# Re-staggering the tail pipeline's stage order over the four token tiles and regrouping the third layernorm

A Trainium2 kernel in raw Bass, reviewed for correctness before it was run.

## The reference

~~~python
import numpy as np
import jax
import jax.numpy as jnp
def _softmax(x, axis=-1):
    return jax.nn.softmax(x, axis=axis)
def _gelu(x):
    return jax.nn.gelu(x, approximate=True)
def _silu(x):
    return jax.nn.silu(x)
def _sigmoid(x):
    return jax.nn.sigmoid(x)
def _layernorm(x, axis=-1, eps=1e-05):
    m = jnp.mean(x, axis=axis, keepdims=True)
    v = jnp.var(x, axis=axis, keepdims=True)
    return (x - m) / jnp.sqrt(v + eps)
def _scatter_add(tgt, idx, src, axis=0):
    return tgt.at[idx].add(src)
def _segment_sum(src, seg, n):
    return jax.ops.segment_sum(src, seg, n)
kernel_name = 'mk_perceiver_d1_seqx_r4_0f7a23'
def setup_inputs(seed: int=0):
    np.random.seed(seed)
    _w = jnp.asarray
    def _rec_inputs():
        import jax
        import jax.numpy as jnp
        _rk = jax.random.key(seed)
        x = -0.0002928 + 1 * jax.random.normal(jax.random.fold_in(_rk, 1), (8, 64, 256), jnp.float32)
        _lenS = 64 - jax.random.randint(jax.random.fold_in(_rk, 7), (8,), 0, max(1, 64 // 4) + 1, jnp.int32)
        _lenS2 = 1601 - jax.random.randint(jax.random.fold_in(_rk, 8), (8,), 0, max(1, 1601 // 4) + 1, jnp.int32)
        _ctx_1024P = jax.random.normal(jax.random.fold_in(_rk, 11), (8, 16, 256), jnp.float32)
        _ctx_1024c = jax.random.dirichlet(jax.random.fold_in(_rk, 511), 0.3 * jnp.ones((16,), jnp.float32), (8, 1601))
        _ctx_1024t = jnp.einsum('bsk,bkd->bsd', _ctx_1024c, _ctx_1024P)
        _ctx_1024t = _ctx_1024t * jax.lax.rsqrt(jnp.mean(jnp.square(_ctx_1024t)) + 1e-12) * 0.953939
        ctx_1024 = 4.13588e-05 + 0.999923 * (_ctx_1024t + 0.3 * jax.random.normal(jax.random.fold_in(_rk, 611), (8, 1601, 256), jnp.float32))
        _validS = jnp.arange(64)[None, :] < _lenS[:, None]
        _validS2 = jnp.arange(1601)[None, :] < _lenS2[:, None]
        _causal = jnp.tril(jnp.ones((64, 64), dtype=bool))
        mask_BxSxS2_bf0 = jnp.logical_not(jnp.ones((8, 64, 1601), dtype=bool))
        return (x, ctx_1024, mask_BxSxS2_bf0)
    x, ctx_1024, mask_BxSxS2_bf0 = _rec_inputs()
    def _L0_xattn_setup():
        import jax, jax.numpy as jnp
        import numpy as np
        HIDDEN = 256
        HEADS = 16
        D_K = HIDDEN // HEADS
        B, LQ, LKV = (4, 256, 512)
        NEG_INF = -1e+18
        key = jax.random.key(seed)
        ks = jax.random.split(key, 12)
        s = 1.0 / np.sqrt(HIDDEN)
        return {'tgt': jax.random.normal(ks[0], (B, LQ, HIDDEN), jnp.float32), 'memory': jax.random.normal(ks[1], (B, LKV, HIDDEN), jnp.float32), 'mask': jnp.zeros((B, LQ, LKV), dtype=bool), 'Wq': jax.random.normal(ks[2], (HIDDEN, HIDDEN), jnp.float32) * s, 'bq': jnp.zeros((HIDDEN,), jnp.float32), 'Wk': jax.random.normal(ks[3], (HIDDEN, HIDDEN), jnp.float32) * s, 'bk': jnp.zeros((HIDDEN,), jnp.float32), 'Wv': jax.random.normal(ks[4], (HIDDEN, HIDDEN), jnp.float32) * s, 'bv': jnp.zeros((HIDDEN,), jnp.float32), 'Wo': jax.random.normal(ks[5], (HIDDEN, HIDDEN), jnp.float32) * s, 'bo': jnp.zeros((HIDDEN,), jnp.float32)}
    _L0_xattn_all = _L0_xattn_setup()
    _L0_xattn_in = {k: v for k, v in _L0_xattn_all.items() if k in ('Wq', 'bq', 'Wk', 'bk', 'Wv', 'bv', 'Wo', 'bo')}
    del _L0_xattn_all
    def _L0_attn_setup():
        import jax, jax.numpy as jnp
        import numpy as np
        E = 256
        H = 16
        D = E // H
        def _mha(x, Wq, bq, Wk, bk, Wv, bv, Wo, bo):
            q = jnp.einsum('bse,hde->bhsd', x, Wq) + bq[None, :, None, :]
            k = jnp.einsum('bse,hde->bhsd', x, Wk) + bk[None, :, None, :]
            v = jnp.einsum('bse,hde->bhsd', x, Wv) + bv[None, :, None, :]
            scores = jnp.einsum('bhsd,bhtd->bhst', q, k) / jnp.sqrt(jnp.asarray(D, x.dtype))
            w = jax.nn.softmax(scores, axis=-1)
            o = jnp.einsum('bhst,bhtd->bhsd', w, v)
            B, _, S, _ = o.shape
            o = jnp.transpose(o, (0, 2, 1, 3)).reshape(B, S, H * D)
            return o @ Wo.T + bo
        key = jax.random.key(seed)
        ks = jax.random.split(key, 9)
        s = 0.02
        return {'hidden_state': jax.random.normal(ks[0], (4, 256, E), jnp.float32), 'Wq': jax.random.normal(ks[1], (H, D, E), jnp.float32) * s, 'bq': jax.random.normal(ks[2], (H, D), jnp.float32) * s, 'Wk': jax.random.normal(ks[3], (H, D, E), jnp.float32) * s, 'bk': jax.random.normal(ks[4], (H, D), jnp.float32) * s, 'Wv': jax.random.normal(ks[5], (H, D, E), jnp.float32) * s, 'bv': jax.random.normal(ks[6], (H, D), jnp.float32) * s, 'Wo': jax.random.normal(ks[7], (E, E), jnp.float32) * s, 'bo': jax.random.normal(ks[8], (E,), jnp.float32) * s}
    _L0_attn_all = _L0_attn_setup()
    _L0_attn_in = {k: v for k, v in _L0_attn_all.items() if k in ('Wq', 'bq', 'Wk', 'bk', 'Wv', 'bv', 'Wo', 'bo')}
    del _L0_attn_all
    def _L0_ffn_setup():
        import jax, jax.numpy as jnp
        import numpy as np
        DIM = 256
        def _reference_tuple_inner(x, W_r, W_k, W_v, mu_r, mu_k):
            B, T, C = x.shape
            x_prev = jnp.concatenate([jnp.zeros((B, 1, C), x.dtype), x[:, :-1, :]], axis=1)
            xr = mu_r * x + (1.0 - mu_r) * x_prev
            xk = mu_k * x + (1.0 - mu_k) * x_prev
            r = jax.nn.sigmoid(jnp.einsum('btc,dc->btd', xr, W_r))
            k = jnp.einsum('btc,dc->btd', xk, W_k)
            k_act = jnp.square(jax.nn.relu(k))
            out = r * jnp.einsum('btc,dc->btd', k_act, W_v)
            new_state = x[:, -1, :]
            return (out, new_state)
        key = jax.random.key(seed)
        ks = jax.random.split(key, 6)
        B, T, C = (8, 512, DIM)
        x = jax.random.normal(ks[0], (B, T, C), dtype=jnp.float32)
        s = 1.0 / np.sqrt(C)
        W_r = jax.random.uniform(ks[1], (C, C), jnp.float32, -s, s)
        W_k = jax.random.uniform(ks[2], (C, C), jnp.float32, -s, s)
        W_v = jax.random.uniform(ks[3], (C, C), jnp.float32, -s, s)
        mu_r = jax.random.uniform(ks[4], (C,), jnp.float32)
        mu_k = jax.random.uniform(ks[5], (C,), jnp.float32)
        return {'x': x, 'W_r': W_r, 'W_k': W_k, 'W_v': W_v, 'mu_r': mu_r, 'mu_k': mu_k}
    _L0_ffn_all = _L0_ffn_setup()
    _L0_ffn_in = {k: v for k, v in _L0_ffn_all.items() if k in ('W_r', 'W_k', 'W_v', 'mu_r', 'mu_k')}
    del _L0_ffn_all
    return {'x': x, 'ctx_1024': ctx_1024, 'mask_BxSxS2_bf0': mask_BxSxS2_bf0, 'L0_xattn_Wq': _L0_xattn_in['Wq'], 'L0_xattn_bq': _L0_xattn_in['bq'], 'L0_xattn_Wk': _L0_xattn_in['Wk'], 'L0_xattn_bk': _L0_xattn_in['bk'], 'L0_xattn_Wv': _L0_xattn_in['Wv'], 'L0_xattn_bv': _L0_xattn_in['bv'], 'L0_xattn_Wo': _L0_xattn_in['Wo'], 'L0_xattn_bo': _L0_xattn_in['bo'], 'L0_attn_Wq': _L0_attn_in['Wq'], 'L0_attn_bq': _L0_attn_in['bq'], 'L0_attn_Wk': _L0_attn_in['Wk'], 'L0_attn_bk': _L0_attn_in['bk'], 'L0_attn_Wv': _L0_attn_in['Wv'], 'L0_attn_bv': _L0_attn_in['bv'], 'L0_attn_Wo': _L0_attn_in['Wo'], 'L0_attn_bo': _L0_attn_in['bo'], 'L0_ffn_W_r': _L0_ffn_in['W_r'], 'L0_ffn_W_k': _L0_ffn_in['W_k'], 'L0_ffn_W_v': _L0_ffn_in['W_v'], 'L0_ffn_mu_r': _L0_ffn_in['mu_r'], 'L0_ffn_mu_k': _L0_ffn_in['mu_k']}
def reference(x, ctx_1024, mask_BxSxS2_bf0, L0_xattn_Wq, L0_xattn_bq, L0_xattn_Wk, L0_xattn_bk, L0_xattn_Wv, L0_xattn_bv, L0_xattn_Wo, L0_xattn_bo, L0_attn_Wq, L0_attn_bq, L0_attn_Wk, L0_attn_bk, L0_attn_Wv, L0_attn_bv, L0_attn_Wo, L0_attn_bo, L0_ffn_W_r, L0_ffn_W_k, L0_ffn_W_v, L0_ffn_mu_r, L0_ffn_mu_k):
    import jax
    import jax.numpy as jnp
    def _L0_xattn_ref(tgt, memory, mask, Wq, bq, Wk, bk, Wv, bv, Wo, bo):
        import jax, jax.numpy as jnp
        import numpy as np
        HIDDEN = 256
        HEADS = 16
        D_K = HIDDEN // HEADS
        B, LQ, LKV = (4, 256, 512)
        NEG_INF = -1e+18
        b = tgt.shape[0]
        def heads(x):
            return x.reshape(b, -1, HEADS, D_K).transpose(0, 2, 1, 3)
        q = heads(tgt @ Wq + bq) / jnp.sqrt(jnp.asarray(D_K, tgt.dtype))
        k = heads(memory @ Wk + bk)
        v = heads(memory @ Wv + bv)
        scores = jnp.einsum('bhqd,bhkd->bhqk', q, k)
        scores = jnp.where(mask[:, None, :, :], NEG_INF, scores)
        attn = jax.nn.softmax(scores, axis=-1)
        ctx = jnp.einsum('bhqk,bhkd->bhqd', attn, v)
        ctx = ctx.transpose(0, 2, 1, 3).reshape(b, -1, HIDDEN)
        return ctx @ Wo + bo
    def _L0_attn_ref(hidden_state, Wq, bq, Wk, bk, Wv, bv, Wo, bo):
        import jax, jax.numpy as jnp
        import numpy as np
        E = 256
        H = 16
        D = E // H
        def _mha(x, Wq, bq, Wk, bk, Wv, bv, Wo, bo):
            q = jnp.einsum('bse,hde->bhsd', x, Wq) + bq[None, :, None, :]
            k = jnp.einsum('bse,hde->bhsd', x, Wk) + bk[None, :, None, :]
            v = jnp.einsum('bse,hde->bhsd', x, Wv) + bv[None, :, None, :]
            scores = jnp.einsum('bhsd,bhtd->bhst', q, k) / jnp.sqrt(jnp.asarray(D, x.dtype))
            w = jax.nn.softmax(scores, axis=-1)
            o = jnp.einsum('bhst,bhtd->bhsd', w, v)
            B, _, S, _ = o.shape
            o = jnp.transpose(o, (0, 2, 1, 3)).reshape(B, S, H * D)
            return o @ Wo.T + bo
        return _mha(hidden_state, Wq, bq, Wk, bk, Wv, bv, Wo, bo)
    def _L0_ffn_ref(x, W_r, W_k, W_v, mu_r, mu_k):
        import jax, jax.numpy as jnp
        import numpy as np
        DIM = 256
        def _reference_tuple_inner(x, W_r, W_k, W_v, mu_r, mu_k):
            B, T, C = x.shape
            x_prev = jnp.concatenate([jnp.zeros((B, 1, C), x.dtype), x[:, :-1, :]], axis=1)
            xr = mu_r * x + (1.0 - mu_r) * x_prev
            xk = mu_k * x + (1.0 - mu_k) * x_prev
            r = jax.nn.sigmoid(jnp.einsum('btc,dc->btd', xr, W_r))
            k = jnp.einsum('btc,dc->btd', xk, W_k)
            k_act = jnp.square(jax.nn.relu(k))
            out = r * jnp.einsum('btc,dc->btd', k_act, W_v)
            new_state = x[:, -1, :]
            return (out, new_state)
        return _reference_tuple_inner(x, W_r, W_k, W_v, mu_r, mu_k)[0]
    x = x + _L0_xattn_ref(_layernorm(x, axis=-1), ctx_1024, mask_BxSxS2_bf0, L0_xattn_Wq, L0_xattn_bq, L0_xattn_Wk, L0_xattn_bk, L0_xattn_Wv, L0_xattn_bv, L0_xattn_Wo, L0_xattn_bo)
    x = x + _L0_attn_ref(_layernorm(x, axis=-1), L0_attn_Wq, L0_attn_bq, L0_attn_Wk, L0_attn_bk, L0_attn_Wv, L0_attn_bv, L0_attn_Wo, L0_attn_bo)
    x = x + _L0_ffn_ref(_layernorm(x, axis=-1), L0_ffn_W_r, L0_ffn_W_k, L0_ffn_W_v, L0_ffn_mu_r, L0_ffn_mu_k)
    return x
_drawn_inputs = setup_inputs
def setup_inputs(seed=0):
    import zlib
    import numpy as np
    out = dict(_drawn_inputs(seed))
    spreads = {'L0_xattn_bq': (0.0, 0.402),
     'L0_xattn_bk': (0.0, 2.0),
     'L0_xattn_bv': (0.0, 0.1),
     'L0_xattn_bo': (0.0, 0.1)}
    factors = {'L0_attn_Wq': 8.0,
     'L0_attn_bq': 54.113,
     'L0_attn_Wk': 8.0,
     'L0_attn_bk': 64.0,
     'L0_attn_bv': 8.0,
     'L0_attn_bo': 3.35,
     'L0_ffn_W_r': 3.231,
     'L0_ffn_mu_r': 7.728}
    for name, (base, spread) in spreads.items():
        noise = np.random.default_rng([zlib.crc32(name.encode()), seed]).standard_normal(out[name].shape)
        drawn = base * np.exp(spread * noise) if base else spread * noise
        out[name] = jnp.asarray(drawn.astype(out[name].dtype))
    for name, factor in factors.items():
        out[name] = (out[name] * factor).astype(out[name].dtype)
    return out
~~~

## The kernel before

This version passed the check below.

Parts that the change does not touch are left out, as marked.

~~~python
import concourse.bass as bass
from concourse import mybir
from contextlib import ExitStack
F32 = mybir.dt.float32
F32R = mybir.dt.float32r
BF16 = mybir.dt.bfloat16
I32 = mybir.dt.int32
U8 = mybir.dt.uint8
ALU = mybir.AluOpType
ACT = mybir.ActivationFunctionType
AX = mybir.AxisListType
P = 128
C_ID, C_PAIR, C_HEAD, C_SIDE = 0, 128, 160, 168
CONSTS = 176
class Ring:
    def __init__(self, banks, filled, freed, per_batch=0):
        self.banks, self.filled, self.freed = banks, filled, freed
        self.n, self.turns = len(banks), per_batch // len(banks)
    def bank(self, u):
        return self.banks[u % self.n]
    def count(self, u, batch):
        return batch * self.turns + u // self.n if self.turns else u // self.n
    def wait_free(self, eng, u, batch=0):
        if u >= self.n:
            eng.wait_ge(self.freed[u % self.n], self.count(u, batch))
    def wait_filled(self, eng, u, batch=0):
        eng.wait_ge(self.filled[u % self.n], self.count(u, batch) + 1)
    def last_fills(self, us):
        last = {}
        for u in us:
            last[u % self.n] = u
        return [(n, u // self.n + 1) for n, u in last.items()]
    def wait_taken(self, eng, us, batch=0):
        for n, count in self.last_fills(us):
            eng.wait_ge(self.freed[n], batch * self.turns + count if self.turns else count)
def perceiver_layer(
    nc, x, ctx, mask, Wq, bq, Wk, bk, Wv, bv, Wo, bo,
    sWq, sbq, sWk, sbk, sWv, sbv, sWo, sbo, fWr, fWk, fWv, mu_r, mu_k, consts, out,
):
    B, LQ, D = x.shape
    LK = ctx.shape[1]
    H = 16
    DK = D // H
    DH = D // P
    G = H // 2
    PAIR = 2 * DK
    KT = -(-LK // P)
    KTAIL = LK - (KT - 1) * P
    KPAD = KT * P
    CH = 402
    NCH = 4
    KS = NCH * CH
    T = B * LQ
    TJ = T // P
    LAST = B - 1
    QSCALE = -1.0 / DK ** 0.5
    MASKED = 2.0 ** 60
    PADDED = 2.0 ** 100
    EPS = 1e-5
    RSQRT_SEED = 0x5F3759DF
    assert T % P == 0 and KS >= LK and CH % 2 == 0 and 2 * LQ == P
    PT_TILES = [range(0, 2), range(2, 6), range(6, 10), range(10, 13)]
    LAST_PT = len(PT_TILES) - 1
    NV = NC = (KT + 1) // 2
    NK = DH * NCH
    NW = 7
    def turns_of(*turns):
        return [[(item.rstrip("0123456789"), int(item.lstrip("PVCKWYXQ"))) for item in turn.split()] for turn in turns]
    WORK = turns_of(
        "P0 P1 P2 P3 V0 V1 V2",
        "P0 P1 P2 P3 V3 V4 C0 C1",
        "P0 P1 P2 P3 V5 C2 V6 C3",
        "P0 P1 P2 P3 C4 C5 C6",
        "P0 P1 P2 P3 K0 K1 K2",
        "P0 P1 P2 P3 K3 K4 K5",
        "P0 P1 P2 P3 K6",
        "P0 P1 P2 P3 K7",
    )
    WORK_LAST = turns_of(
        "P0 P1 P2 P3 V0 V1 V2",
        "P0 P1 P2 P3 V3 V4 V5",
        "P0 P1 P2 P3 V6 W0 W1",
        "P0 P1 P2 P3 Y0 Y1 Y2 W2",
        "P0 P1 P2 P3 W3 W4 W5",
        "P0 P1 P2 P3 W6 X0 X1",
        "P0 P1 P2 P3 X2 QK0",
        "P0 P1 P2 P3 QK1 QK2",
    )
    EARLY = TJ - 1
    def uses(work):
        order = [("P", g, n) if kind == "P" else (kind, n) for g in range(G) for kind, n in work[g]]
        return {item: n for n, item in enumerate(order)}
    USE, USE_LAST = uses(WORK), uses(WORK_LAST)
    PER = len(USE)
    PIECES = [range(0, 4), range(4, 8), range(8, 12), range(12, KT)]
    XQ = {item: n for n, item in enumerate([("X", 0), ("X", 1), ("Q", 0), ("Q", 1)])}
    FIRST = [("C", n) for n in range(NC)] + [("K", n) for n in range(NK)]
    FUSE = {item: n for n, item in enumerate(FIRST)}
    BASE = len(FIRST)
    STAGES = ["Y", "X", "QK", "V", "S0", "S1", "T0", "T1", "O", "OT", "Y2", "X3", "F", "FV"]
    SKEW = [0, 0, 2, 2]
    NORM_TILES = [range(0, 2), range(2, 3), range(3, 4)]
    TAIL = sorted(((n, j) for n in range(len(STAGES)) for j in range(TJ) if j >= EARLY or n >= 3),
                  key=lambda nj: (nj[0] + SKEW[nj[1]], nj[1]))
    TAIL = [(STAGES[n], j) for n, j in TAIL]
    TUSE = {item: n for n, item in enumerate(TAIL)}
    with ExitStack() as stack:
        def sb(name, shape, dt):
            return stack.enter_context(nc.sbuf_tensor(name, shape, dt))
        def sem(name):
            return stack.enter_context(nc.semaphore(name))
        context = sb("context", [P, KT, D], F32)
        ctxT_hi = sb("ctxT_hi", [P, DH, KPAD], F32R)
        ctxT_lo = sb("ctxT_lo", [P, DH, KPAD], F32R)
        keysT = sb("keysT", [P, 2, DH, KS], F32)
        k_stack = sb("k_stack", [3 * PAIR, G, KS], F32R)
        q_stack = sb("q_stack", [3 * PAIR, G, P], F32R)
        probs = sb("probs", [P, 2, KPAD], F32)
        probsT = sb("probsT", [P, 4, KT, P], F32)
        values = sb("values", [P, KT, D], F32)
        mask_b = sb("mask_b", [P, LK], U8)
        mask_add = sb("mask_add", [P, KS], BF16)
        wk_hi = sb("wk_hi", [P, DH, D], F32R)
        wk_lo = sb("wk_lo", [P, DH, D], F32R)
        wv_hi = sb("wv_hi", [P, DH, D], F32R)
        wv_lo = sb("wv_lo", [P, DH, D], F32R)
        wo = sb("wo", [P, DH, D], F32)
        attnT = sb("attnT", [P, DH, T], F32)
        xres = sb("xres", [P, TJ, D], F32)
        cst = sb("cst", [P, CONSTS], F32)
        cols = sb("cols", [P, 2, DH], F32)
        q_scale = sb("q_scale", [P, 2], F32)
        q_bias = sb("q_bias", [P, DH, 2], F32)
        bv_row = sb("bv_row", [P, 2, D], F32)
        bo_row = sb("bo_row", [P, D], F32)
        xmin = sb("xmin", [P, 2], F32)
        psums = sb("psums", [P, G], F32)
        precip = sb("precip", [P, 4], F32)
        pair_recip = sb("pair_recip", [P, 4, PAIR], F32)
        recipT = sb("recipT", [P, P], F32)
        prod = sb("prod", [P, 2, LQ], F32)
        stats = sb("stats", [P, TJ, 6], F32)
        mv = sb("mv", [P, TJ, 2], F32)
        rstd = sb("rstd", [P, TJ], F32)
        newton = sb("newton", [P, 5, TJ], F32)
        newton_bits = sb("newton_bits", [P, 1, TJ], I32)
        sbv_col = sb("sbv_col", [P, 3, DH], F32)
        sbo_row = sb("sbo_row", [P, D], F32)
        mus = sb("mus", [P, 2, 2, DH], F32)
        ident = cst[:, C_ID:C_ID + P]
        pair_mask = cst[:, C_PAIR:C_PAIR + PAIR]
        head_mask = cst[:, C_HEAD:C_HEAD + H // DH]
        side_mask = cst[:, C_SIDE:C_SIDE + 2]
        flat_pT = probsT[:, :, :, :].rearrange("p a b c -> p (a b c)")
        flat_p = probs[:, :, :].rearrange("p a b -> p (a b)")
        flat_v = values[:, :, :].rearrange("p a b -> p (a b)")
        flat_c = context[:, :, :].rearrange("p a b -> p (a b)")
        flat_k = keysT[:, :, :, :].rearrange("p a b c -> p (a b c)")
        def part(flat, at, *shape):
            size = 1
            for s in shape:
                size *= s
            v = flat[:, at:at + size]
            if len(shape) == 2:
                return v.rearrange("p (a b) -> p a b", b=shape[1])
            if len(shape) == 3:
                return v.rearrange("p (a b c) -> p a b c", b=shape[1], c=shape[2])
            return v.rearrange("p (a b c d) -> p a b c d", b=shape[1], c=shape[2], d=shape[3])
        xn = part(flat_p, 0, TJ, D)
        xnT = part(flat_p, TJ * D, DH, T)
        w_raw = part(flat_v, 0, 3, DH, D)
        q_pair = part(flat_pT, 2560, DH, B, 2, LQ)
        q_pair_hi = part(flat_c, 0, DH, B, 2, LQ)
        q_pair_lo = part(flat_pT, 4608, DH, B, 2, LQ)
        Q_LO_TILE = 4608 // (KT * P)
        score_banks = stack.enter_context(nc.psum_tensor("score_banks", [P, NCH, 512], F32))
        ring_banks = [stack.enter_context(nc.psum_tensor(f"ring{n}", [P, 512], F32)) for n in range(3)]
        pv_bank = stack.enter_context(nc.psum_tensor("pv_bank", [P, 512], F32))
        q_dram = nc.dram_tensor("q_pairs", (2, B, DH, P, P), F32, kind="Internal").ap()
        x_loaded = sem("x_loaded")
        w_loaded = [sem(f"w_loaded{n}") for n in range(3)]
        piece_loaded = [sem(f"piece_loaded{n}") for n in range(len(PIECES))]
        bias_loaded = sem("bias_loaded")
        small_loaded = sem("small_loaded")
        context_loaded = sem("context_loaded")
        mask_loaded = sem("mask_loaded")
        q_hi_stored = sem("q_hi_stored")
        q_lo_stored = sem("q_lo_stored")
        q0_stored = sem("q0_stored")
        q_first_loaded = sem("q_first_loaded")
        q_second_loaded = sem("q_second_loaded")
        stacked = [sem(f"stacked{g}") for g in range(G)]
        tail_w_loaded = sem("tail_w_loaded")
        out_stored = sem("out_stored")
        dve_step = sem("dve_step")
        act_step = sem("act_step")
        pads_ready = sem("pads_ready")
        xn_ready = sem("xn_ready")
        q_scale_ready = sem("q_scale_ready")
        q_pair_ready = sem("q_pair_ready")
        q_hi_ready = sem("q_hi_ready")
        q_lo_ready = sem("q_lo_ready")
        bo_added = sem("bo_added")
        w_hi_ready = sem("w_hi_ready")
        wk_ready = sem("wk_ready")
        wv_ready = sem("wv_ready")
        hi_ready = sem("hi_ready")
        mask_ready = sem("mask_ready")
        scores_ready = sem("scores_ready")
        masked_ready = sem("masked_ready")
        probs_ready = sem("probs_ready")
        recip_step = sem("recip_step")
        pair_recip_ready = sem("pair_recip_ready")
        pv_ready = sem("pv_ready")
        prod_ready = sem("prod_ready")
        pv_free = sem("pv_free")
        ring = Ring(ring_banks, [sem(f"filled{n}") for n in range(3)], [sem(f"freed{n}") for n in range(3)], PER)
        xq = Ring([score_banks[:, n, :] for n in range(NCH)], [sem(f"xq_filled{n}") for n in range(4)], [sem(f"xq_freed{n}") for n in range(4)])
        tail_banks = [score_banks[:, n, :] for n in range(NCH)] + [r[:, :] for r in ring_banks] + [pv_bank[:, :]]
        tring = Ring(tail_banks, [sem(f"tfilled{n}") for n in range(8)], [sem(f"tfreed{n}") for n in range(8)])
        assert PER % 3 == 0
        def use(item, last=False):
            return BASE + (USE_LAST if last else USE)[item]
        w_nat = part(flat_k, 0, NW, DH, D)
        wT6 = part(flat_c, 0, 6, DH, D)
        wT1 = sb("wT1", [P, DH, D], F32)
        def wT(n):
            return wT6[:, n] if n < 6 else wT1
        W_Q, W_K, W_V, W_O, W_FR, W_FK, W_FV = range(NW)
        HH = H // DH
        VW = DK + 1
        at_k = NW * DH * D
        xn2 = part(flat_k, at_k, TJ, D)
        xnT2 = part(flat_k, at_k + TJ * D, TJ, DH, P)
        q2T = part(flat_k, 0, TJ, DH, P)
        k2T = part(flat_k, TJ * D, TJ, DH, P)
        xrT = part(flat_k, 2 * TJ * D, TJ, DH, P)
        xkT = part(flat_p, TJ * 2 * D, TJ, DH, P)
        k2_diag = part(flat_pT, 0, 2 * DH * 2, HH, LQ)
        p2T = part(flat_pT, 2 * DH * 2 * HH * LQ, 2 * DH, 4, P)
        p2 = part(flat_p, 0, 2 * DH, HH, LQ)
        v2 = part(flat_v, 0, TJ * 2, G, 2 * VW)
        o2 = part(flat_v, TJ * 2 * G * 2 * VW, TJ, D)
        kaT, gate = xnT2, xn2
        xn2_ready = sem("xn2_ready")
        diag_ready = [sem("diag_ready0"), sem("diag_ready1")]
        ones_ready = sem("ones_ready")
        bias_added = sem("bias_added")
        p2_ready = [sem("p2_ready0"), sem("p2_ready1")]
        xn3_ready = sem("xn3_ready")
        scaled_ready = sem("scaled_ready")
        relu_ready = sem("relu_ready")
        ka_ready = sem("ka_ready")
        sum_ready = sem("sum_ready")
        def wait_qk(eng, j):
            if j < EARLY:
                ring.wait_taken(eng, [use(("QK", j), True)], LAST)
            else:
                tring.wait_taken(eng, [TUSE["QK", j]])
        max2 = sb("max2", [P, TJ, DH, HH], F32)
        recip2 = sb("recip2", [P, TJ, H], F32)
        def load_context(eng, b):
            src = ctx[b] if type(b) is int else \
                ctx.rearrange("b s d -> (b s d)")[bass.ds(b, LK * D)].rearrange("(s d) -> s d", d=D)
            eng.dma_start(context[:, 0:KT - 1, :],
                          src[0:(KT - 1) * P, :].rearrange("(t p) d -> p t d", p=P)).then_inc(context_loaded, 16)
            eng.dma_start(context[0:KTAIL, KT - 1, :], src[(KT - 1) * P:LK, :]).then_inc(context_loaded, 16)
        def stackings(g, b):
            return (b + 1) * 48 + (48 if g == 1 else 0)
        SMALL = 16 * 10
        PADS = 3
        block = stack.enter_context(nc.Block())
        @block.sync
        def _(sp):
            sp.dma_start(xres[:, :, :], x.rearrange("(j b) q d -> (b q) j d", b=2)).then_inc(x_loaded, 16)
            sp.dma_start(cst[:, :], consts).then_inc(x_loaded, 16)
            def load_mask(b):
                for h2 in range(2):
                    src = mask[b] if type(b) is int else \
                        mask.rearrange("b q s -> (b q s)")[bass.ds(b, LQ * LK)].rearrange("(q s) -> q s", s=LK)
                    sp.dma_start(mask_b[h2 * LQ:(h2 + 1) * LQ, :], src).then_inc(mask_loaded, 16)
            def load_q(b, second, pairs=range(4), loaded=None):
                for n, which in enumerate((0, 1, 0)):
                    src = q_dram[which, b, second] if type(b) is int else \
                        q_dram.rearrange("w b h r c -> (w b h r c)")[bass.ds(b + (which * B * DH + second) * P * P, P * P)]\
                        .rearrange("(r c) -> r c", c=P)
                    g = second * 4 + pairs[0]
                    sp.dma_start(q_stack[n * PAIR:(n + 1) * PAIR, g:g + len(pairs), :].bitcast(F32),
                                 src.rearrange("(p r) c -> r p c", p=4)[:, pairs[0]:pairs[-1] + 1])\
                      .then_inc(loaded or (q_second_loaded if second else q_first_loaded), 16)
            def stack_keys(half, pairs=range(4)):
                for p in pairs:
                    g = 4 * half + p
                    for n, which in enumerate((0, 0, 1)):
                        sp.dma_start(k_stack[n * PAIR:(n + 1) * PAIR, g, :].bitcast(F32),
                                     keysT[p * PAIR:(p + 1) * PAIR, which, half, :])\
                          .then_inc(stacked[g], 16)
            def load_piece(n):
                tiles = PIECES[n]
                full = min(tiles[-1] + 1, KT - 1)
                if full > tiles[0]:
                    sp.dma_start(context[:, tiles[0]:full, :],
# ... lines 303 to 568 left out
        def _(dve):
# ... lines 570 to 637 left out
            HI = NC + NK
# ... lines 639 to 721 left out
            for stage, j in TAIL:
# ... lines 723 to 755 left out
                elif stage == "Y2":
                    dve.wait_ge(bias_added, j + 1)
                    add_projection(j, bank, freed)
                    tiles = next(t for t in NORM_TILES if j in t)
                    if j == tiles[-1]:
                        tring.wait_taken(dve, [TUSE["Y2", i] for i in tiles])
# ... lines 762 to 995 left out
_INS = ["x", "ctx_1024", "mask_BxSxS2_bf0",
# ... lines 997 to 1009 left out
def kernel(**inputs):
# ... lines 1011 to 1016 left out
    for name in _INS:
        a = _np.ascontiguousarray(inputs[name])
        arrays[f"in_{name}_dram"] = a
        args.append(nc.dram_tensor(f"in_{name}_dram", a.shape, _mybir.dt.from_np(a.dtype), kind="ExternalInput").ap())
    a = shape_constants(_np)
    arrays["in_consts_dram"] = a
    args.append(nc.dram_tensor("in_consts_dram", a.shape, _mybir.dt.from_np(a.dtype), kind="ExternalInput").ap())
    args.append(nc.dram_tensor("out_0_dram", (8, 64, 256), _mybir.dt.float32, kind="ExternalOutput").ap())
# ... lines 1025 to 1028 left out
~~~

## The change

The tail runs fourteen stages for four 128-token tiles, interleaved by a per-tile skew into one list, `TAIL`, that also numbers the PSUM bank uses. The change staggers tile 1 one step behind tile 0 and tiles 2 and 3 three steps behind, so that an engine is less often handed the same stage twice in a row. The layernorm before the feed-forward block now runs in two batches, tiles 0–1 and tiles 2–3, which saves one round of small Vector instructions.

~~~diff
--- before.py
+++ after.py
@@ -97,10 +97,10 @@
     FIRST = [("C", n) for n in range(NC)] + [("K", n) for n in range(NK)]
     FUSE = {item: n for n, item in enumerate(FIRST)}
     BASE = len(FIRST)
     STAGES = ["Y", "X", "QK", "V", "S0", "S1", "T0", "T1", "O", "OT", "Y2", "X3", "F", "FV"]
-    SKEW = [0, 0, 2, 2]
-    NORM_TILES = [range(0, 2), range(2, 3), range(3, 4)]
+    SKEW = [0, 1, 3, 3]
+    NORM_TILES = [range(0, 2), range(2, 4)]
     TAIL = sorted(((n, j) for n in range(len(STAGES)) for j in range(TJ) if j >= EARLY or n >= 3),
                   key=lambda nj: (nj[0] + SKEW[nj[1]], nj[1]))
     TAIL = [(STAGES[n], j) for n, j in TAIL]
     TUSE = {item: n for n, item in enumerate(TAIL)}
~~~

## The check

The check is the build for the chip, then a run in the instruction-level simulator with its race detector on. The run must end, and the outputs must be finite and agree with the reference within bounds. The ways it can end:

A. it passes
B. a data race: two accesses to the same memory (SBUF, PSUM or DRAM) that nothing orders, a PSUM bank conflict among them
C. a semaphore race: a wait that different increments can meet, or an increment or clear that is not ordered with a wait and can change what the wait sees
D. deadlock or hang: instructions wait on each other for ever, whether the build finds the cycle, the simulator stops, or the run times out
E. NaN or inf turns up in an output or on the way
F. wrong values: finite, but they differ from the reference by more than the check allows
G. a read of memory that was never written or still holds another tile's data, or an access out of bounds
H. the build refuses the kernel: no space, an operand or instruction that the hardware rules do not allow, or a check of the builder such as low-precision accumulation
I. the chip stops the program with an error

## The review, before the run

**What the change touches.** `SKEW` and `NORM_TILES` are schedule data. `TAIL` is sorted by `(nj[0] + SKEW[nj[1]], nj[1])`. Its position gives `TUSE`, hence the bank (`u % 8`) and the semaphore count (`u // 8`). The Vector program walks it with `for stage, j in TAIL:`. The PE and ScalarE programs are not shown. Since fills are numbered by `TUSE`, PE must fill each bank's uses in the same order, and it likely walks the same list.

**New order, by key.**
- 3: V0, Y3 (uses 0–1)
- 4: S0/0, V1, X/3 (2–4)
- 5: S1/0, S0/1, QK3 (5–7)
- 6: T0/0, S1/1, V2, V3 (8–11)
- 7: T1/0, T0/1, S0/2, S0/3 (12–15)
- 8: O0, T1/1, S1/2, S1/3 (16–19)
- 9: OT0, O1, T0/2, T0/3 (20–23)
- 10: Y2/0, OT1, T1/2, T1/3 (24–27)
- 11: X3/0 (28), Y2/1 (29), O2, O3

**Least trusted place: the third layernorm of tiles 0 and 1.** `Y2` is stage 10 and `X3` is stage 11. Tile 0's X3 has key 11 + 0, and tile 1's Y2 has key 10 + 1. The tie is broken by j, so X3/0 comes before Y2/1.

The first group is still `range(0, 2)`. Vector normalises it only under `if j == tiles[-1]:`, which is in Y2/1. Before that it runs `tring.wait_taken(dve, [TUSE["Y2", i] for i in tiles])`, which means `freed[0] >= 4` (use 24) and `freed[5] >= 4` (use 29). The second count needs PE to have filled use 29.

PE reaches use 28 first. X3/0 transposes normalised tile 0, so PE must wait there on `xn3_ready`, which can rise only after the group's normalisation. Vector is also in order: after T1/3 it meets X3/0, ahead of its own Y2/1 branch. If Vector takes the X3 bank, it waits for a fill of bank 4 that PE cannot issue. If another engine takes it, Vector stops in Y2/1 instead, waiting for use 29.

The cycle is PE X3/0 → normalisation in Vector's Y2/1 → PE Y2/1 → PE X3/0. It does not matter whether `xn3_ready` counts tiles or groups, because no increment has happened yet.

The old skew gave both Y2/0 and Y2/1 key 10 (uses 27, 28) and both X3 key 11 (uses 31, 32). The pair was therefore normalised before either transpose. The new skew would need tile 0 and tile 1 in separate groups.

**Second group.** Tiles 2 and 3 share skew 3. Both Y2 have key 13 and both X3 key 14, so `range(2, 4)` is consistent.

**Other items checked.**
- Per-stage tile order: the skew is non-decreasing, so every stage still visits j in order. Waits such as `dve.wait_ge(bias_added, j + 1)` stay monotone.
- Data order within a tile: stage numbers still increase, and only the grouped layernorm depends across tiles in the visible code.
- `p2` and `p2T` have four blocks, consistent with two tiles in flight. T0/0 (key 6) precedes S0/2 (key 7). T0/1 and S0/3 tie at 7 with tile 1 first. Reuse is no tighter than before.
- `k2_diag`: QK3 at key 5 ties with S0/1, the same relation as before at key 4.
- Ring numbering: `TUSE` is rebuilt from the list. There are 47 uses over eight banks, and `wait_free` counts follow.
- `kaT, gate = xnT2, xn2` have a slice per tile, as do `xrT`, `xkT` and `o2`, so the stagger adds no overlap between tiles.
- Buffer shapes, dtypes and allocation are unchanged, so a build refusal or wrong values has little to grow from.

The remaining doubt is that the PE program is hidden. If it lacked the `xn3_ready` wait, the result would be a race, but the earlier version passed a race-checked run.

A 4%, B 3%, C 2%, D 88%, E 0.5%, F 1%, G 0.5%, H 0.5%, I 0.5%.

Forecast: D

## The result

The version deadlocked.

~~~text
DeadlockException: Deadlock detected!
simulate(): machine quiescent with 21 timeline(s) still parked — deadlock:
  core 0 I-1309: parked on SemWait { wait: SyncWait { sync_type: semaphore, id: 167, ant_name: Some("tfilled4"), wait_mode: sem_ge_imm, wait_value: Some(4), wait_reg: None }, receive_overhead_ns: 11 }
  core 0 I-2814: parked on DeviceAcquire { device: Engine { engine: PE, component: WAIT_STAGE }, role: OTHER, parts: DeviceParts { mask: 65535, mode: 0 } }
  core 0 I-2814: parked on SemWait { wait: SyncWait { sync_type: semaphore, id: 186, ant_name: Some("xn3_ready"), wait_mode: sem_ge_imm, wait_value: Some(1), wait_reg: None }, receive_overhead_ns: 29 }
  core 0 I-2815: parked on DeviceAcquire { device: Engine { engine: PE, component: WAIT_STAGE }, role: OTHER, parts: DeviceParts { mask: 65535, mode: 0 } }
  core 0 I-2817: parked on DeviceAcquire { device: Engine { engine: PE, component: WAIT_STAGE }, role: OTHER, parts: DeviceParts { mask: 65535, mode: 0 } }
  core 0 I-292: parked on SemWait { wait: SyncWait { sync_type: semaphore, id: 190, ant_name: Some("sum_ready"), wait_mode: sem_ge_imm, wait_value: Some(1), wait_reg: None }, receive_overhead_ns: 0 }
  core 0 I-2948: parked on SemWait { wait: SyncWait { sync_type: semaphore, id: 96, ant_name: Some("barrier_Pool_Activation_PE_DVE_SP_gather"), wait_mode: sem_ge_imm, wait_value: Some(4), wait_reg: None }, receive_overhead_ns: 8 }
  core 0 I-771: parked on SemWait { wait: SyncWait { sync_type: semaphore, id: 167, ant_name: Some("tfilled4"), wait_mode: sem_ge_imm, wait_value: Some(4), wait_reg: None }, receive_overhead_ns: 8 }
  core 0 I-772: parked on DeviceAcquire { device: Engine { engine: Activation, component: WAIT_STAGE }, role: OTHER, parts: DeviceParts { mask: 65535, mode: 0 } }
  core 0 I-773: parked on DeviceAcquire { device: Engine { engine: Activation, component: WAIT_STAGE }, role: OTHER, parts: DeviceParts { mask: 65535, mode: 0 } }
  core 0 I-774: parked on DeviceAcquire { device: Engine { engine: Activation, component: WAIT_STAGE }, role: OTHER, parts: DeviceParts { mask: 65535, mode: 0 } }
  core 0 I-776: parked on DeviceAcquire { device: Engine { engine: Activation, component: WAIT_STAGE }, role: OTHER, parts: DeviceParts { mask: 65535, mode: 0 } }
  core 0 I-777: parked on DeviceAcquire { device: Engine { engine: Activation, component: WAIT_STAGE }, role: OTHER, parts: DeviceParts { mask: 65535, mode: 0 } }
  core 0 I-779: parked on DeviceAcquire { device: Engine { engine: Activation, component: WAIT_STAGE }, role: OTHER, parts: DeviceParts { mask: 65535, mode: 0 } }
[cut]
~~~

## The repair

A later version passed the same check. Against the failing version:

~~~diff
--- before.py
+++ after.py
@@ -92,19 +92,19 @@
         return {item: n for n, item in enumerate(order)}
     USE, USE_LAST = uses(WORK), uses(WORK_LAST)
     PER = len(USE)
     PIECES = [range(0, 4), range(4, 8), range(8, 12), range(12, KT)]
     XQ = {item: n for n, item in enumerate([("X", 0), ("X", 1), ("Q", 0), ("Q", 1)])}
     FIRST = [("C", n) for n in range(NC)] + [("K", n) for n in range(NK)]
     FUSE = {item: n for n, item in enumerate(FIRST)}
     BASE = len(FIRST)
     STAGES = ["Y", "X", "QK", "V", "S0", "S1", "T0", "T1", "O", "OT", "Y2", "X3", "F", "FV"]
-    SKEW = [0, 1, 3, 3]
+    SKEW = [0, 0, 3, 3]
     NORM_TILES = [range(0, 2), range(2, 4)]
     TAIL = sorted(((n, j) for n in range(len(STAGES)) for j in range(TJ) if j >= EARLY or n >= 3),
                   key=lambda nj: (nj[0] + SKEW[nj[1]], nj[1]))
     TAIL = [(STAGES[n], j) for n, j in TAIL]
     TUSE = {item: n for n, item in enumerate(TAIL)}
     with ExitStack() as stack:
         def sb(name, shape, dt):
             return stack.enter_context(nc.sbuf_tensor(name, shape, dt))
         def sem(name):
~~~

## Why

**The cause.** Two lines of the change disagree: `SKEW = [0, 1, 3, 3]` and `NORM_TILES = [range(0, 2), range(2, 4)]`. The first group is the same `range(0, 2)` as before. What changed for it is that tiles 0 and 1 no longer share a skew.

`TAIL` is sorted by `(nj[0] + SKEW[nj[1]], nj[1])`. `Y2` is stage 10 and `X3` is stage 11. X3 of tile 0 gets key 11 + 0, and Y2 of tile 1 gets key 10 + 1. The tie goes to the lower tile, so X3/0 comes first.

Counting the sorted list from zero, keys 3 to 5 hold uses 0–1, 2–4 and 5–7. Keys 6 to 10 hold four uses each, 8 to 27. Key 11 starts with X3/0 as use 28 and Y2/1 as use 29.

**The cycle, in code order.**
- X3/0 needs tile 0 normalised, and tiles 0 and 1 are normalised together.
- Vector normalises them only under `if j == tiles[-1]:`, which for `range(0, 2)` lies inside Y2/1. Its wait there, `tring.wait_taken(dve, [TUSE["Y2", i] for i in tiles])`, also requires use 29 to have been filled and taken.
- PE fills the ring in use order, so it meets X3/0 before it can fill Y2/1.

PE therefore waits in X3/0 for a normalisation that comes only after Y2/1, which PE has not issued.

**The message.** An instruction in the PE queue is parked on `xn3_ready` at value 1, the first increment. Two instructions are parked on `tfilled4` at value 4. Use 28 is bank 28 % 8 = 4, and `wait_filled` asks for 28 // 8 + 1 = 4, so both wait for the X3/0 fill.

I-771 stands just before I-772 to I-779 in the listing, and those are held at the Activation wait stage, so I-771 is very likely ScalarE's. The engine of I-1309 is not printed. Vector is the natural candidate, because its loop meets X3/0 before its Y2/1 branch. The waits on `sum_ready` and on the barrier fit work downstream of the stall.

**The repair.** The only line changed is `SKEW = [0, 0, 3, 3]`. Tiles 0 and 1 again have Y2 at key 10 (uses 25 and 26) and X3 at key 11 (uses 29 and 30). Both projections of the group precede both X3 uses, and PE can reach the fill that Vector needs. This removes the cycle itself and does not merely quiet the simulator.

`NORM_TILES = [range(0, 2), range(2, 4)]` stays in the passing version, so pairing tiles 2 and 3 is not at fault. They share skew 3, which puts both Y2 at key 13 and both X3 at key 14. The skew of 3 for these tiles also stays.

Keeping tile 1 at skew 1 and splitting the first group into `range(0, 1), range(1, 2)` should also break the cycle; not run.

**Not settled.** The PE and ScalarE programs and most of the Vector loop are left out, and the list of parked timelines is cut. The evidence does not show Vector's exact stopping point by name, nor whether `xn3_ready` rises per tile or per group. Neither changes the cycle, since the wait is for the first increment.

## On a chip

It would hang on a chip too: the waits form a closed circle in the programs themselves, and no timing can supply the missing increment. The printed code and the parked waits together show the circle, and the Trainium skill's page "Debugging Trainium Hangs" names unsatisfiable semaphore waits as a cause of kernel hangs.

## The review in hindsight

The review named the cause and chose the right letter. The deciding step was: "The tie is broken by j, so X3/0 comes before Y2/1." It then set that order against the branch `if j == tiles[-1]:` and closed the circle through PE.

Its use numbers held. Use 28 gives bank 4 and count 4, which is exactly the `tfilled4` value in the message, and PE is parked on `xn3_ready` as it said. It left open which engine takes the X3 bank and showed that the cycle stands either way. That was the right treatment of a program that is left out.

It also cleared the second group by showing that tiles 2 and 3 share a skew, and the repair keeps that line. Its suggested cure, separate groups for tiles 0 and 1, differs from the repair, which restores their common skew. Both put a group's last Y2 before its first X3, but only the second was run.

## What to carry to other kernels

When a schedule is generated by sorting, list the new order around every step that works on a group of items. The last producer of a group must come before the first consumer of any member, on every engine that walks the list in order. Work out ties in the sort key by hand, because a one-step stagger can land a consumer and a producer on the same key. When a skew table and a grouping table change together, check each pair of grouped items against both tables.
